# Earlier start of the feed-forward phase: scratch layout, weight loads and first row tiles moved into the tail of the cross-attention phase

A Trainium2 kernel in raw Bass, reviewed for correctness before it was run.

## The reference

~~~python
import numpy as np
import jax
import jax.numpy as jnp
def _softmax(x, axis=-1):
    return jax.nn.softmax(x, axis=axis)
def _gelu(x):
    return jax.nn.gelu(x, approximate=True)
def _silu(x):
    return jax.nn.silu(x)
def _sigmoid(x):
    return jax.nn.sigmoid(x)
def _layernorm(x, axis=-1, eps=1e-05):
    m = jnp.mean(x, axis=axis, keepdims=True)
    v = jnp.var(x, axis=axis, keepdims=True)
    return (x - m) / jnp.sqrt(v + eps)
def _scatter_add(tgt, idx, src, axis=0):
    return tgt.at[idx].add(src)
def _segment_sum(src, seg, n):
    return jax.ops.segment_sum(src, seg, n)
kernel_name = 'mk_decoder_postln_d1_seqx_r4_b71158'
def setup_inputs(seed: int=0):
    np.random.seed(seed)
    _w = jnp.asarray
    def _rec_inputs():
        import jax
        import jax.numpy as jnp
        _rk = jax.random.key(seed)
        x = 7.22e-05 + 1 * jax.random.normal(jax.random.fold_in(_rk, 1), (16, 256, 512), jnp.float32)
        _lenS = 256 - jax.random.randint(jax.random.fold_in(_rk, 7), (16,), 0, max(1, 256 // 4) + 1, jnp.int32)
        _lenS2 = 256 - jax.random.randint(jax.random.fold_in(_rk, 8), (16,), 0, max(1, 256 // 4) + 1, jnp.int32)
        _ctx_2048P = jax.random.normal(jax.random.fold_in(_rk, 11), (16, 16, 512), jnp.float32)
        _ctx_2048c = jax.random.dirichlet(jax.random.fold_in(_rk, 511), 0.3 * jnp.ones((16,), jnp.float32), (16, 256))
        _ctx_2048t = jnp.einsum('bsk,bkd->bsd', _ctx_2048c, _ctx_2048P)
        _ctx_2048t = _ctx_2048t * jax.lax.rsqrt(jnp.mean(jnp.square(_ctx_2048t)) + 1e-12) * 0.953939
        ctx_2048 = 4.13588e-05 + 0.999923 * (_ctx_2048t + 0.3 * jax.random.normal(jax.random.fold_in(_rk, 611), (16, 256, 512), jnp.float32))
        return (x, ctx_2048)
    x, ctx_2048 = _rec_inputs()
    def _L0_attn_setup():
        import jax, jax.numpy as jnp
        import numpy as np
        BATCH, SEQ, D_MODEL, N_HEADS, D_HEAD = (2, 512, 512, 16, 128)
        ATTN_SCALE = np.sqrt(D_HEAD).astype(np.float32)
        IGNORE = jnp.float32(-100000.0)
        key = jax.random.key(seed)
        ks = jax.random.split(key, 5)
        init = 1.0 / np.sqrt(D_MODEL)
        return {'x': jax.random.normal(ks[0], (BATCH, SEQ, D_MODEL), jnp.float32), 'W_Q': jax.random.normal(ks[1], (N_HEADS, D_MODEL, D_HEAD), jnp.float32) * init, 'W_K': jax.random.normal(ks[2], (N_HEADS, D_MODEL, D_HEAD), jnp.float32) * init, 'W_V': jax.random.normal(ks[3], (N_HEADS, D_MODEL, D_HEAD), jnp.float32) * init, 'W_O': jax.random.normal(ks[4], (N_HEADS, D_HEAD, D_MODEL), jnp.float32) * init, 'b_Q': jnp.zeros((N_HEADS, D_HEAD), jnp.float32), 'b_K': jnp.zeros((N_HEADS, D_HEAD), jnp.float32), 'b_V': jnp.zeros((N_HEADS, D_HEAD), jnp.float32), 'b_O': jnp.zeros((D_MODEL,), jnp.float32)}
    _L0_attn_all = _L0_attn_setup()
    _L0_attn_in = {k: v for k, v in _L0_attn_all.items() if k in ('W_Q', 'W_K', 'W_V', 'W_O', 'b_Q', 'b_K', 'b_V', 'b_O')}
    del _L0_attn_all
    def _L0_xattn_setup():
        import jax, jax.numpy as jnp
        import numpy as np
        B, S, DIM, HD = (4, 256, 512, 128)
        H = DIM // HD
        GN_EPS = 0.001
        def _decay_masks(n_heads, seq_len):
            gam = 1.0 - 2.0 ** (-5.0 - jnp.arange(n_heads, dtype=jnp.float32))
            idx = jnp.arange(seq_len, dtype=jnp.float32)
            expo = idx[None, :] - idx[:, None]
            D = jnp.where(expo[None, :, :] <= 0, gam[:, None, None] ** expo[None, :, :], 0.0)
            return D / jnp.sqrt(D.sum(axis=-1))[:, None, :]
        key = jax.random.key(seed)
        ks = jax.random.split(key, 8)
        x = jax.random.normal(ks[0], (B, S, DIM), dtype=jnp.float32)
        k = jax.random.normal(ks[1], (B, S, DIM), dtype=jnp.float32)
        v = jax.random.normal(ks[2], (B, S, DIM), dtype=jnp.float32)
        Wh = jax.random.normal(ks[3], (H, HD, HD), dtype=jnp.float32) / np.sqrt(HD)
        wg_w = jax.random.normal(ks[4], (DIM, DIM), dtype=jnp.float32) / np.sqrt(DIM)
        wo_w = jax.random.normal(ks[5], (DIM, DIM), dtype=jnp.float32) / np.sqrt(DIM)
        gn_gamma = jnp.ones((DIM,), dtype=jnp.float32)
        gn_beta = jnp.zeros((DIM,), dtype=jnp.float32)
        return {'x': x, 'k': k, 'v': v, 'Wh': Wh, 'wg_w': wg_w, 'wo_w': wo_w, 'gn_gamma': gn_gamma, 'gn_beta': gn_beta}
    _L0_xattn_all = _L0_xattn_setup()
    _L0_xattn_in = {k: v for k, v in _L0_xattn_all.items() if k in ('Wh', 'wg_w', 'wo_w', 'gn_gamma', 'gn_beta')}
    del _L0_xattn_all
    def _L0_ffn_setup():
        import jax, jax.numpy as jnp
        import numpy as np
        EPS = 1e-08
        def _quantize(w):
            gamma = jnp.mean(jnp.abs(w))
            return jnp.clip(jnp.round(w / (gamma + EPS)), -1.0, 1.0)
        def _bitlinear(x, w):
            return jnp.matmul(x, _quantize(w).T)
        key = jax.random.key(seed)
        k1, k2, k3, k4 = jax.random.split(key, 4)
        d, h = (512, 1408)
        x = jax.random.normal(k1, (4, 512, d), dtype=jnp.float32)
        w1 = jax.random.normal(k2, (h, d), dtype=jnp.float32)
        w2 = jax.random.normal(k3, (h, d), dtype=jnp.float32)
        w3 = jax.random.normal(k4, (d, h), dtype=jnp.float32)
        return {'x': x, 'w1': w1, 'w2': w2, 'w3': w3}
    _L0_ffn_all = _L0_ffn_setup()
    _L0_ffn_in = {k: v for k, v in _L0_ffn_all.items() if k in ('w1', 'w2', 'w3')}
    del _L0_ffn_all
    return {'x': x, 'ctx_2048': ctx_2048, 'L0_attn_W_Q': _L0_attn_in['W_Q'], 'L0_attn_W_K': _L0_attn_in['W_K'], 'L0_attn_W_V': _L0_attn_in['W_V'], 'L0_attn_W_O': _L0_attn_in['W_O'], 'L0_attn_b_Q': _L0_attn_in['b_Q'], 'L0_attn_b_K': _L0_attn_in['b_K'], 'L0_attn_b_V': _L0_attn_in['b_V'], 'L0_attn_b_O': _L0_attn_in['b_O'], 'L0_xattn_Wh': _L0_xattn_in['Wh'], 'L0_xattn_wg_w': _L0_xattn_in['wg_w'], 'L0_xattn_wo_w': _L0_xattn_in['wo_w'], 'L0_xattn_gn_gamma': _L0_xattn_in['gn_gamma'], 'L0_xattn_gn_beta': _L0_xattn_in['gn_beta'], 'L0_ffn_w1': _L0_ffn_in['w1'], 'L0_ffn_w2': _L0_ffn_in['w2'], 'L0_ffn_w3': _L0_ffn_in['w3']}
def reference(x, ctx_2048, L0_attn_W_Q, L0_attn_W_K, L0_attn_W_V, L0_attn_W_O, L0_attn_b_Q, L0_attn_b_K, L0_attn_b_V, L0_attn_b_O, L0_xattn_Wh, L0_xattn_wg_w, L0_xattn_wo_w, L0_xattn_gn_gamma, L0_xattn_gn_beta, L0_ffn_w1, L0_ffn_w2, L0_ffn_w3):
    import jax
    import jax.numpy as jnp
    def _L0_attn_ref(x, W_Q, W_K, W_V, W_O, b_Q, b_K, b_V, b_O):
        import jax, jax.numpy as jnp
        import numpy as np
        BATCH, SEQ, D_MODEL, N_HEADS, D_HEAD = (2, 512, 512, 16, 128)
        ATTN_SCALE = np.sqrt(D_HEAD).astype(np.float32)
        IGNORE = jnp.float32(-100000.0)
        q = jnp.einsum('bpd,hde->bphe', x, W_Q) + b_Q
        k = jnp.einsum('bpd,hde->bphe', x, W_K) + b_K
        v = jnp.einsum('bpd,hde->bphe', x, W_V) + b_V
        scores = jnp.einsum('bqhe,bkhe->bhqk', q, k) / ATTN_SCALE
        S = x.shape[1]
        causal = jnp.tril(jnp.ones((S, S), bool))
        scores = jnp.where(causal, scores, IGNORE)
        attn = jax.nn.softmax(scores, axis=-1)
        z = jnp.einsum('bkhe,bhqk->bqhe', v, attn)
        out = jnp.einsum('bqhe,hed->bqd', z, W_O) + b_O
        return out
    def _L0_xattn_ref(x, k, v, Wh, wg_w, wo_w, gn_gamma, gn_beta):
        import jax, jax.numpy as jnp
        import numpy as np
        B, S, DIM, HD = (4, 256, 512, 128)
        H = DIM // HD
        GN_EPS = 0.001
        def _decay_masks(n_heads, seq_len):
            gam = 1.0 - 2.0 ** (-5.0 - jnp.arange(n_heads, dtype=jnp.float32))
            idx = jnp.arange(seq_len, dtype=jnp.float32)
            expo = idx[None, :] - idx[:, None]
            D = jnp.where(expo[None, :, :] <= 0, gam[:, None, None] ** expo[None, :, :], 0.0)
            return D / jnp.sqrt(D.sum(axis=-1))[:, None, :]
        b, s, dim = x.shape
        h, hd, _ = Wh.shape
        xh = x.reshape(b, s, h, hd)
        kh = k.reshape(b, s, h, hd)
        vh = v.reshape(b, s, h, hd)
        Q = jnp.einsum('bshd,hde->bshe', xh, Wh)
        K = jnp.einsum('bshd,hde->bshe', kh, Wh)
        V = jnp.einsum('bshd,hde->bshe', vh, Wh)
        scores = jnp.einsum('bshe,bthe->bhst', Q, K) / jnp.sqrt(jnp.float32(hd))
        Dn = _decay_masks(h, s)
        masked = scores * Dn[None, :, :, :]
        A = jnp.maximum(jnp.abs(masked.sum(axis=0)), 1.0)
        O = jnp.einsum('hst,bthe->bshe', A, V).reshape(b, s, dim)
        mu = O.mean(axis=-1, keepdims=True)
        var = O.var(axis=-1, keepdims=True)
        Y = (O - mu) / jnp.sqrt(var + GN_EPS) * gn_gamma + gn_beta
        W = jax.nn.relu(x @ wg_w)
        return W * Y @ wo_w
    def _L0_ffn_ref(x, w1, w2, w3):
        import jax, jax.numpy as jnp
        import numpy as np
        EPS = 1e-08
        def _quantize(w):
            gamma = jnp.mean(jnp.abs(w))
            return jnp.clip(jnp.round(w / (gamma + EPS)), -1.0, 1.0)
        def _bitlinear(x, w):
            return jnp.matmul(x, _quantize(w).T)
        x1 = _bitlinear(x, w1)
        x2 = _bitlinear(x, w2)
        hidden = jax.nn.sigmoid(x1) * x2
        return _bitlinear(hidden, w3)
    x = _layernorm(x + _L0_attn_ref(x, L0_attn_W_Q, L0_attn_W_K, L0_attn_W_V, L0_attn_W_O, L0_attn_b_Q, L0_attn_b_K, L0_attn_b_V, L0_attn_b_O), axis=-1)
    x = _layernorm(x + _L0_xattn_ref(x, ctx_2048, ctx_2048, L0_xattn_Wh, L0_xattn_wg_w, L0_xattn_wo_w, L0_xattn_gn_gamma, L0_xattn_gn_beta), axis=-1)
    x = _layernorm(x + _L0_ffn_ref(x, L0_ffn_w1, L0_ffn_w2, L0_ffn_w3), axis=-1)
    return x
_drawn_inputs = setup_inputs
def setup_inputs(seed=0):
    import zlib
    import numpy as np
    out = dict(_drawn_inputs(seed))
    spreads = {'L0_attn_b_Q': (0.0, 0.1),
     'L0_attn_b_K': (0.0, 0.1),
     'L0_attn_b_V': (0.0, 0.1),
     'L0_attn_b_O': (0.0, 0.1),
     'L0_xattn_gn_gamma': (1.0, 0.2),
     'L0_xattn_gn_beta': (0.0, 0.1)}
    factors = {}
    for name, (base, spread) in spreads.items():
        noise = np.random.default_rng([zlib.crc32(name.encode()), seed]).standard_normal(out[name].shape)
        drawn = base * np.exp(spread * noise) if base else spread * noise
        out[name] = jnp.asarray(drawn.astype(out[name].dtype))
    for name, factor in factors.items():
        out[name] = (out[name] * factor).astype(out[name].dtype)
    return out
~~~

## The kernel before

This version passed the check below.

Parts that the change does not touch are left out, as marked.

~~~python
from contextlib import ExitStack
import concourse.bass as bass
from concourse import mybir
F32 = mybir.dt.float32
F32R = mybir.dt.float32r
ACT = mybir.ActivationFunctionType
ALU = mybir.AluOpType
AX_X = mybir.AxisListType.X
P = 128
BATCH, SEQ, DIM = 16, 256, 512
HEADS, DH = 16, 128
CH = DIM // P
TPB = SEQ // P
TILES = BATCH * TPB
GROUPS, GH = 4, 4
STEPS = BATCH * GH
UNITS = 16
RING = 4
KEYS = P + SEQ
MASKED = -1e30
LN_EPS = 1e-5
GN_EPS = 1e-3
XH = DIM // DH
PAIRS = BATCH // 2
FF = 1408
FC = FF // P
ABS_COLS = DIM * FF // P // (GROUPS * BATCH)
HALVES = (range(0, 2), range(2, 4))
SPLIT_LAST = ((0, 1, 2), (3, 4, 5), (6, 7), (8, 9))
SPLIT_FIRST = ((10, 11), (), (12, 13, 14, 15), ())
SPLIT_BEFORE = range(0, 10)
# ... lines 32 to 77 left out
def decoder_kernel(nc, t, out):
    with ExitStack() as ctx:
        def sb(name, shape, dt=F32, scope=ctx):
            return scope.enter_context(nc.sbuf_tensor(name, shape, dt))
        def sem(name):
            return ctx.enter_context(nc.semaphore(name))
        psum = ctx.enter_context(nc.psum_tensor("psum", [P, 8, 512], F32))
# ... lines 85 to 136 left out
        zeros = sb("zeros", [P, P], F32, cross_1)
        power_all = sb("power_all", [P, TILES, 1], F32, cross_1)
        xq_hi = sb("xq_hi", [P, 2, XH, SEQ], F32R, cross_1)
        xq_lo = sb("xq_lo", [P, 2, XH, SEQ], F32R, cross_1)
# ... lines 141 to 148 left out
        xv_lo = sb("xv_lo", [P, TPB, XH, 2, DH], F32R, cross_2)
        gate = sb("gate", [P, 4, DIM], F32, cross_2)
        y_raw = sb("y_raw", [P, 2, DIM], F32, cross_2)
        wyt_hi = sb("wyt_hi", [P, 2, CH, P], F32R, cross_2)
        wyt_lo = sb("wyt_lo", [P, 2, CH, P], F32R, cross_2)
        gamma = sb("gamma", [P, DIM], F32, cross_2)
        beta = sb("beta", [P, DIM], F32, cross_2)
        wgo_hi = sb("wgo_hi", [P, 2, CH, DIM], F32R, cross_2)
        unsplit = ExitStack()
        wgo_raw = sb("wgo_raw", [P, 2, CH, DIM], F32, unsplit)
        unsplit.close()
        wgo_lo = sb("wgo_lo", [P, 2, CH, DIM], F32R, cross_2)
        cross_2.close()
        cross.close()
        ffn = ExitStack()
        f_raw = sb("f_raw", [P, RING, 512], F32, ffn)
        f_neg = sb("f_neg", [P, 2, 512], F32, ffn)
        f_w = sb("f_w", [P, 3 * FC, 512], F32R, ffn)
        xn2 = sb("xn2", [P, 2, TPB, DIM], F32, ffn)
        xt2_hi = sb("xt2_hi", [P, 2, CH, SEQ], F32R, ffn)
        xt2_lo = sb("xt2_lo", [P, 2, CH, SEQ], F32R, ffn)
        sig = sb("sig", [P, 2, 512], F32, ffn)
        hid = sb("hid", [P, 2, 512], F32, ffn)
        hid_hi = sb("hid_hi", [P, 2, 512], F32R, ffn)
        hid_lo = sb("hid_lo", [P, 2, 512], F32R, ffn)
        y3 = sb("y3", [P, 4, DIM], F32, ffn)
        ffn.close()
        def bias_of(b, kind, h):
            column = (b.hg * 3 + kind) * GH + h
            return bias_all[:, column:column + 1] if isinstance(column, int) else bias_all[:, bass.ds(column, 1)]
        UNIT_V, UNIT_QK, UNIT_O = 0, 4, 12
        def unit_qk(kind, h):
            return UNIT_QK + 2 * h + kind
        s_const = sem("s_const")
        s_primed = sem("s_primed")
        s_wdma = [sem(f"s_wdma{i}") for i in range(RING)]
        s_xdma = [sem(f"s_xdma{i}") for i in range(2)]
# ... lines 186 to 198 left out
        s_fdma = [sem(f"s_fdma{i}") for i in range(RING)]
        names = ("s_bo s_bn s_aggr s_var s_rdev s_mean s_xn s_xt s_xthi s_xtlo s_ctxhi s_ctxlo s_xq s_xqhi s_xqlo s_xs "
                 "s_g s_ghi s_glo s_whsplit s_wh s_araw s_ahi s_alo s_back s_xv s_xvhi s_xvlo s_xo s_gate s_relu "
                 "s_yc s_ys s_wy s_wyt s_wythi s_wytlo s_xout s_res s_gohi s_golo s_abs s_ones "
# ... lines 203 to 210 left out
        def _(sp):
# ... lines 212 to 268 left out
            inner_x(GROUPS - 1, False)
            sp.wait_ge(s_acc, after(GROUPS * TILES))
            for dst, src in ((wx_raw, "w_head"), (decay, "decay")):
                sp.dma_start(dst[:, :, :], t[src]).then_inc(s_const2, 16)
            def load_ctx(n, b):
                if not isinstance(n, int) or n >= 2:
                    sp.wait_ge(s_ctxlo, after(n - 1))
                sp.dma_start(ctx_raw[:, b.slot, :], pick(t["ctxT"].rearrange("b p n -> p b n"), b.index)
                             ).then_inc(s_ctxdma[b.slot], 16)
            def pass_1(b):
                load_ctx(b.index, b)
                if b.first:
                    sp.dma_start(wgo_raw[:, 0, :, :], t["w_gate"]).then_inc(s_wgo[0], 16)
                elif b.last:
                    sp.dma_start(wgo_raw[:, 1, :, :], t["w_out"]).then_inc(s_wgo[1], 16)
            over_batches(sp, pass_1)
            load_ctx(BATCH, Batch(0))
            load_ctx(BATCH + 1, Batch(1))
            sp.wait_ge(s_xs, after(BATCH))
            sp.wait_ge(s_alo, after(1))
            for dst, src in ((gamma, "gamma"), (beta, "beta")):
                sp.dma_start(dst[:, :], t[src]).then_inc(s_gdma, 16)
            with sp.Fori(0, PAIRS - 1) as p:
                load_ctx(2 * p + BATCH + 2, Batch(2, p))
                load_ctx(2 * p + BATCH + 3, Batch(3, p))
            sp.wait_ge(s_res, after(TILES))
            for u in range(3 * FC):
                if u >= RING:
                    sp.wait_ge(s_fw, after(u - RING + 1))
                sp.dma_start(f_raw[:, u % RING, :], t["w_ffn"][u, :, :]).then_inc(s_fdma[u % RING], 16)
            def store(p):
                for k in range(4):
                    sp.wait_ge(s_y3n, after(4 * p + k + 1))
                    sp.dma_start(pick(out, 4 * p + k), y3[:, k, :]).then_inc(s_yout, 16)
            with sp.Fori(0, PAIRS) as p:
                store(p)
            sp.wait_ge(s_yout, after(16 * TILES))
        @block.gpsimd
        def _(pool):
            for group in progress, later:
                for s in group:
                    pool.sem_inc(s, 1)
                pool.sem_inc(s_primed, 1)
            def split_x(b):
                pool.wait_ge(s_xdma[b.slot], (PAIRS * b.hg + b.half + 1) * 16)
                if not b.start:
                    pool.wait_ge(s_k, after(GH * (b.all - 1)))
                hi = x_hi[:, b.slot, :, :].rearrange("p c n -> p (c n)")
# ... lines 317 to 335 left out
            with pool.Fori(1, GROUPS) as hg:
# ... lines 337 to 340 left out
                split_x(Batch(BATCH - 1, 0, hg))
            pool.wait_ge(s_acc, after(GROUPS * TILES))
            for constant, value in ((power_all[:, :, :], -0.5), (power[:, :, :], -0.5),
                                    (ones_r[:, :].bitcast(F32), 1.0), (zeros[:, :], 0.0)):
                nc.gpsimd.memset(constant, value).then_inc(s_ones, 1)
            def inverse_root(n, k, count, out_ap):
                pool.wait_ge(s_var, after(n + 1))
                nc.gpsimd.tensor_tensor(out=out_ap, in0=variance[:, k:k + count, :], in1=power[:, 0:count, :],
                                        op=ALU.pow).then_inc(s_rdev, 1)
            def stat_column(which, tile, count, column):
                st = stats[which][:, tile:tile + count, :] if isinstance(tile, int) else \
# ... lines 352 to 365 left out
            nc.gpsimd.tensor_tensor(out=stats[0][:, :, 1:2], in0=stats[0][:, :, 1:2], in1=power_all[:, :, :],
                                    op=ALU.pow).then_inc(s_rdev, 1)
            def pass_1(b):
                ctx_split(b.index, b)
# ... lines 370 to 390 left out
        def _(pe):
            def mm3(out_ap, left, right, first, last):
                (lh, ll), (rh, rl) = left, right
                pe.matmul(out_ap, lh, rh, start=first, stop=False, skip_group_check=True)
# ... lines 395 to 485 left out
            def transpose_rows(rows, slot, base):
                for c in range(CH):
                    for tt in range(TPB):
                        mm = pe.transpose(bank[base + c // 2][:, c % 2 * SEQ + tt * P:c % 2 * SEQ + (tt + 1) * P],
                                          rows[:, slot, tt, c * P:(c + 1) * P], ident[:, :])
                mm.then_inc(s_xt, 1)
            pe.wait_ge(s_acc, after(GROUPS * TILES))
            pe.wait_ge(s_const2, 32)
            for h in range(XH):
# ... lines 495 to 501 left out
            def cross_rows(b):
                pe.wait_ge(s_xn, after(b.index + 1))
                pe.wait_ge(s_xtlo, after(b.index))
                transpose_rows(xn, b.slot, 0)
# ... lines 506 to 534 left out
            def cross_values(p, j, tt):
                pe.wait_ge(s_ctxlo, after(2 * p + BATCH + j + 1))
                for h in range(XH):
                    c = [x[:, j, h, tt * P:(tt + 1) * P] for x in (ctx_hi, ctx_lo)]
                    w = [x[:, h, :] for x in (wh_hi, wh_lo)]
                    mm = mm3(bank[2 + tt][:, h * DH:(h + 1) * DH], c, w, True, True)
                mm.then_inc(s_xv, 1)
            def rows_2(p, j):
                pe.wait_ge(s_xn, after(2 * p + BATCH + j + 1))
                transpose_rows(xn, j, 0 if isinstance(p, int) and p == 0 else 2)
            def cross_mix(p, st):
                for h in range(XH):
# ... lines 547 to 554 left out
                        pe.matmul(ps, ones_r[:, :], v[0][:, 1, :], start=False, stop=False, skip_group_check=True)
                        mm = pe.matmul(ps, ones_r[:, :], v[1][:, 1, :], start=False, stop=True,
                                       skip_group_check=True)
                mm.then_inc(s_xo, 1)
            def gate_rows(p, k, parts=range(2)):
                pe.wait_ge(s_xtlo, after(2 * p + BATCH + k // 2 + 1))
                if k:
                    pe.wait_ge(s_relu, after(4 * p + k))
                else:
                    pe.wait_ge(s_res, after(4 * p))
                for c in [c for part in parts for c in HALVES[part]]:
                    x = [x[:, k // 2, c, k % 2 * P:(k % 2 + 1) * P] for x in (xt_hi, xt_lo)]
                    mm = mm3(bank[0], x, [x[:, 0, c, :] for x in (wgo_hi, wgo_lo)], c == 0, c == CH - 1)
                if parts[-1] == 1:
                    mm.then_inc(s_gate, 1)
            def turn_wy(p, k):
                pe.wait_ge(s_wy, after(4 * p + k + 1))
                for c in range(CH):
                    mm = pe.transpose(bank[2 + k % 2][:, c * P:(c + 1) * P], gate[:, k, c * P:(c + 1) * P],
                                      ident[:, :])
                mm.then_inc(s_wyt, 1)
            def cross_output(p, k):
                pe.wait_ge(s_wytlo, after(4 * p + k + 1))
                if k == 1:
                    pe.wait_ge(s_relu, after(4 * p + 4))
                elif k:
                    pe.wait_ge(s_res, after(4 * p + k - 1))
                for c in range(CH):
                    mm = mm3(bank[1 - k % 2], [x[:, k % 2, c, :] for x in (wyt_hi, wyt_lo)],
                             [x[:, 1, c, :] for x in (wgo_hi, wgo_lo)], c == 0, c == CH - 1)
                mm.then_inc(s_xout, 1)
# ... lines 586 to 600 left out
            def pass_2(p, more):
# ... lines 602 to 619 left out
                gate_rows(p, 3, [0])
                if more:
                    pe.wait_ge(s_xvlo, after(4 * p + 8))
                turn_wy(p, 0)
                gate_rows(p, 3, [1])
                turn_wy(p, 1)
                pe.wait_ge(s_golo, after(2))
                cross_output(p, 0)
                turn_wy(p, 2)
                cross_output(p, 1)
                turn_wy(p, 3)
                cross_output(p, 2)
                if more:
                    pe.wait_ge(s_wytlo, after(4 * p + 4))
                    rows_2(p + 1, 1)
                cross_output(p, 3)
            with pe.Fori(0, PAIRS - 1) as p:
                pass_2(p, True)
            pass_2(PAIRS - 1, False)
            pe.wait_ge(s_res, after(TILES))
            def rows_3(p, j):
                pe.wait_ge(s_xn, after(2 * p + 2 * BATCH + j + 1))
                transpose_rows(xn2, j, 2 - 2 * j)
            def up(p, f, first):
                if first:
                    pe.wait_ge(s_fw, after(3 * f + 2))
                if f >= 2:
                    pe.wait_ge(s_hid, after(FC * p + f - 1))
                else:
                    pe.wait_ge(s_xtlo, after(2 * p + 2 * BATCH + 2))
                for m in range(2):
                    for c in range(CH):
                        w = f_w[:, 3 * f + m, c * P:(c + 1) * P]
                        for i, x in enumerate((xt2_hi, xt2_lo)):
                            mm = pe.matmul(bank[f % 2 * 2 + m].rearrange("p (j n) -> p j n", j=2), w, x[:, :, c, :],
                                           start=(c == 0 and i == 0), stop=(c == CH - 1 and i == 1),
                                           skip_group_check=True)
                mm.then_inc(s_up, 1)
            def down(p, f, first):
                if first:
                    pe.wait_ge(s_fw, after(3 * f + 3))
                pe.wait_ge(s_hlo, after(FC * p + f + 1))
                if f == 0:
                    pe.wait_ge(s_y3, after(4 * p))
                for k in range(4):
                    for i, x in enumerate((hid_hi, hid_lo)):
                        mm = pe.matmul(bank[4 + k], x[:, f % 2, k * P:(k + 1) * P], f_w[:, 3 * f + 2, :],
                                       start=(f == 0 and i == 0), stop=(f == FC - 1 and i == 1),
                                       skip_group_check=True)
                mm.then_inc(s_down, 1)
            rows_3(0, 0)
            rows_3(0, 1)
            pe.wait_ge(s_thr, after(1))
            def pass_3(p, first, more):
                for f in range(FC):
                    up(p, f, first)
                    if more and f == FC - 1:
                        pe.wait_ge(s_hid, after(FC * p + FC - 1))
                        rows_3(p + 1, 0)
                    if f >= 1:
                        down(p, f - 1, first)
                if more:
                    pe.wait_ge(s_hid, after(FC * p + FC))
                    rows_3(p + 1, 1)
                down(p, FC - 1, first)
            pass_3(0, True, True)
            with pe.Fori(1, PAIRS - 1) as p:
                pass_3(p, False, True)
            pass_3(PAIRS - 1, False, False)
        SCALE = float(DH) ** -0.5
        @block.scalar
        def _(act):
            def split_w(hg, u):
                act.wait_ge(s_wdma[u % RING], (hg * (UNITS // RING) + u // RING + 1) * 16)
                if not isinstance(hg, int) or hg:
                    if u >= UNIT_O:
                        act.wait_ge(s_o, after(hg * TILES))
                    elif UNIT_V <= u < UNIT_V + CH:
                        act.wait_ge(s_v, after(hg * TILES))
                    else:
                        act.wait_ge(s_k, after(hg * STEPS - GH + (u - UNIT_QK) // 2 + 1))
# ... lines 701 to 728 left out
            def sum_abs(b):
                act.wait_ge(s_absdma[b.slot], (PAIRS * b.hg + b.half + 1) * 16)
                for m in range(3):
                    piece = w_abs[:, b.slot, m * ABS_COLS:(m + 1) * ABS_COLS]
# ... lines 733 to 764 left out
            over_groups(act, attend)
            act.wait_ge(s_acc, after(GROUPS * TILES))
            act.wait_ge(s_const2, 32)
            def ctx_split(n, b):
                act.wait_ge(s_ctxdma[b.slot], (n // 2 + 1) * 16 if isinstance(n, int) else
                            (b.half + 1) * 16 if n is b.index else (b.half + 1 + PAIRS) * 16)
                nc.scalar.copy(ctx_hi[:, b.slot, :, :].rearrange("p c n -> p (c n)"), ctx_raw[:, b.slot, :]
                               ).then_inc(s_ctxhi, 1)
            def split_banks(hi, base, done):
                nc.scalar.copy(hi, psum[:, base:base + 2, :]).then_inc(done, 1)
            def xt_split(n, slot, base):
                act.wait_ge(s_xt, after(n + 1))
                split_banks(xt_hi[:, slot, :, :].rearrange("p (a c) n -> p a (c n)", a=2), base, s_xthi)
            def xq_split(b):
# ... lines 779 to 786 left out
            def pass_1(b):
                if not b.start:
                    act.wait_ge(s_xs, after(b.index - 1))
                ctx_split(b.index, b)
                if not b.last:
                    if not b.first:
                        act.wait_ge(s_xq, after(b.index))
                    xt_split(b.next().index, b.next().slot, 0)
                xq_split(b)
                if b.first:
                    wgo_split(0)
            def wgo_split(i):
# ... lines 799 to 802 left out
            ctx_split(BATCH, Batch(0))
            act.wait_ge(s_xq, after(BATCH - 1))
            xt_split(BATCH, 0, 0)
            act.wait_ge(s_xs, after(BATCH))
            ctx_split(BATCH + 1, Batch(1))
            act.wait_ge(s_araw, after(3))
            nc.scalar.copy(a_hi[:, :, :], a_raw[:, :, :]).then_inc(s_ahi, 1)
            def xv_split(p, j, tt):
                act.wait_ge(s_xv, after(4 * p + 2 * j + tt + 1))
                act.wait_ge(s_xo, after(2 * p))
                nc.scalar.copy(xv_hi[:, tt, :, j, :], bank[2 + tt].rearrange("p (h e) -> p h e", h=XH)
                               ).then_inc(s_xvhi, 1)
            def keep_rows(n, rows, j, p):
                act.wait_ge(s_xn, after(n + 1))
                nc.scalar.copy(pick(acc, 4 * p + 2 * j, TPB), rows[:, j, :, :]).then_inc(s_back, 1)
            def relu(p, k):
                act.wait_ge(s_gate, after(4 * p + k + 1))
                act.wait_ge(s_wyt, after(4 * p))
                nc.scalar.activation(gate[:, k, :], bank[0], ACT.Relu).then_inc(s_relu, 1)
            def wyt_split(p, k):
                act.wait_ge(s_wyt, after(4 * p + k + 1))
                act.wait_ge(s_xout, after(4 * p + k - 1) if k else after(4 * p))
                nc.scalar.copy(wyt_hi[:, k % 2, :, :].rearrange("p c n -> p (c n)"), bank[2 + k % 2]
                               ).then_inc(s_wythi, 1)
            for tt in range(TPB):
                xv_split(0, 0, tt)
            keep_rows(BATCH, xn, 0, 0)
            for tt in range(TPB):
                xv_split(0, 1, tt)
            xt_split(BATCH + 1, 1, 0)
            keep_rows(BATCH + 1, xn, 1, 0)
            wgo_split(1)
            def pass_2(p, more):
                if more:
                    for j in range(2):
                        act.wait_ge(s_xv, after(4 * p + 2 * j + 2))
                        ctx_split(2 * p + BATCH + 2 + j, Batch(2 + j, p))
                relu(p, 0)
# ... lines 841 to 846 left out
                    keep_rows(2 * p + BATCH + 2, xn, 0, p + 1)
                relu(p, 2)
                if more:
                    xv_split(p + 1, 1, 0)
                    xv_split(p + 1, 1, 1)
                wyt_split(p, 0)
                relu(p, 3)
                for k in range(1, 4):
                    wyt_split(p, k)
                if more:
                    xt_split(2 * p + BATCH + 3, 1, 2)
                    keep_rows(2 * p + BATCH + 3, xn, 1, p + 1)
            with act.Fori(0, PAIRS - 1) as p:
                pass_2(p, True)
            pass_2(PAIRS - 1, False)
            def xt2_split(p, j):
                act.wait_ge(s_xt, after(2 * p + 2 * BATCH + j + 1))
                split_banks(xt2_hi[:, j, :, :].rearrange("p (a c) n -> p a (c n)", a=2), 2 - 2 * j, s_xthi)
            def hidden(p, f):
                n = FC * p + f
                act.wait_ge(s_up, after(n + 1))
                act.wait_ge(s_hid, after(n - min(f, 1)))
                nc.scalar.activation(sig[:, f % 2, :], bank[f % 2 * 2], ACT.Sigmoid).then_inc(s_sig, 1)
                act.wait_ge(s_hid, after(n + 1))
                act.wait_ge(s_down, after(n - min(f, 1)))
                nc.scalar.copy(hid_hi[:, f % 2, :], hid[:, f % 2, :]).then_inc(s_hhi, 1)
            for j in range(2):
                xt2_split(0, j)
                keep_rows(2 * BATCH + j, xn2, j, 0)
            def pass_3(p, more):
                for f in range(FC):
                    hidden(p, f)
                    if more and f in (6, 7):
                        keep_rows(2 * p + 2 * BATCH + 2 + f - 6, xn2, f - 6, p + 1)
                if more:
                    for j in range(2):
                        xt2_split(p + 1, j)
            with act.Fori(0, PAIRS - 1) as p:
                pass_3(p, True)
            pass_3(PAIRS - 1, False)
        @block.vector
        def _(dve):
# ... lines 889 to 949 left out
            def keep_stats_1(b):
# ... lines 951 to 956 left out
                st = stats[0][:, n:n + TPB, :] if isinstance(n, int) else stats[0][:, bass.ds(n, TPB), :]
                nc.vector.tensor_copy(st, bn[:, 0:TPB, :]).then_inc(s_mean, 1)
            dve.wait_ge(s_primed, 1)
            dve.wait_ge(s_xhi, after(1))
# ... lines 961 to 1006 left out
            keep_stats_1(b)
            dve.wait_ge(s_mean, after(BATCH))
            nc.vector.tensor_scalar(stats[0][:, :, 1:2], stats[0][:, :, 1:2], LN_EPS, None, ALU.add
                                    ).then_inc(s_var, 1)
            def minus(out_ap, a, hi, done):
                nc.vector.tensor_tensor(out=out_ap, in0=a, in1=hi.bitcast(F32), op=ALU.subtract).then_inc(done, 1)
            def row_variance(n, event, lag, k, ins, eps):
                row_stats(n, k, ins)
                dve.wait_ge(s_rdev, after(event + 1 - lag))
                nc.vector.tensor_scalar(variance[:, k:k + len(ins), :], bn[:, k:k + len(ins), 1:2], eps, None, ALU.add
                                        ).then_inc(s_var, 1)
            def sum_stats(which, n, event, lag, tile, k, count):
                row_variance(n, event, lag, k, [pick(acc, tile + i) for i in range(count)], LN_EPS)
                st = stats[which][:, tile:tile + count, :] if isinstance(tile, int) else \
                    stats[which][:, bass.ds(tile, count), :]
                nc.vector.tensor_copy(st[:, :, 0:1], bn[:, k:k + count, 0:1]).then_inc(s_mean, 1)
            def normal_rows(which, tile, rows, slot):
                for tt in range(TPB):
                    st = pick(stats[which], tile + tt)
                    last = nc.vector.tensor_scalar(rows[:, slot, tt, :], pick(acc, tile + tt), st[:, 0:1], st[:, 1:2],
                                                   ALU.subtract, ALU.mult)
                last.then_inc(s_xn, 1)
            def norm_1(b):
                if not b.start:
                    dve.wait_ge(s_xt, after(b.index - 1))
                normal_rows(0, TPB * b.index, xn, b.slot)
            def xt_low(n, slot, base, hi, lo):
                dve.wait_ge(s_xthi, after(n + 1))
                minus(lo[:, slot, :, :].rearrange("p (a c) n -> p a (c n)", a=2), psum[:, base:base + 2, :],
                      hi[:, slot, :, :].rearrange("p (a c) n -> p a (c n)", a=2), s_xtlo)
            def xq_low(b):
                dve.wait_ge(s_xqhi, after(b.index + 1))
                minus(xq_lo[:, b.slot, :, :].rearrange("p (a h) n -> p a (h n)", a=2), psum[:, 2:4, :],
                      xq_hi[:, b.slot, :, :].rearrange("p (a h) n -> p a (h n)", a=2), s_xqlo)
            dve.wait_ge(s_rdev, after(1))
            norm_1(Batch(0))
            norm_1(Batch(1))
# ... lines 1044 to 1060 left out
            def pass_1(b):
# ... lines 1062 to 1064 left out
                if isinstance(b.index, int) and b.index >= BATCH - 2:
                    dve.wait_ge(s_xt, after(b.index + 1))
                    normal_rows(0, TPB * b.slot, xn, b.slot)
                else:
# ... lines 1069 to 1079 left out
            def norm_2(p, j):
                n = 2 * p + j
                dve.wait_ge(s_xt, after(n + BATCH - 1))
                dve.wait_ge(s_back, after(n - 1))
                normal_rows(0, TPB * n, xn, j)
            def xv_low(p, j, tt):
                dve.wait_ge(s_xvhi, after(4 * p + 2 * j + tt + 1))
                minus(xv_lo[:, tt, :, j, :], bank[2 + tt].rearrange("p (h e) -> p h e", h=XH),
                      xv_hi[:, tt, :, j, :], s_xvlo)
            xt_low(BATCH, 0, 0, xt_hi, xt_lo)
            dve.wait_ge(s_ahi, after(1))
            minus(a_lo[:, :, :], a_raw[:, :, :], a_hi[:, :, :], s_alo)
            for tt in range(TPB):
                xv_low(0, 0, tt)
            for tt in range(TPB):
                xv_low(0, 1, tt)
            xt_low(BATCH + 1, 1, 0, xt_hi, xt_lo)
            dve.wait_ge(s_gdma, 32)
            N1 = TILES
            S1 = 1
            def group(p, k):
                return psum[:, 4 + 2 * (k % 2):6 + 2 * (k % 2), :].rearrange(
                    "p a (h j e) -> p (a h) j e", h=2, j=2)[:, :, k // 2, :]
            def group_stats(p, k):
                dve.wait_ge(s_xo, after(2 * p + k % 2 + 1))
                row_variance(8 * p + N1 + k, 8 * p + S1 + k, 2, 2 + k % 2, [group(p, k)], GN_EPS)
            def group_norm(p, k):
                y = y_raw[:, k % 2, :]
                nc.vector.scalar_tensor_tensor(out=y.rearrange("p (h e) -> p h e", h=XH), in0=group(p, k),
                                               scalar=bn[:, 2 + k % 2, 0:1],
                                               in1=gamma[:, :].rearrange("p (h e) -> p h e", h=XH),
                                               op0=ALU.subtract, op1=ALU.mult).then_inc(s_yc, 1)
                dve.wait_ge(s_yc, after(4 * p + k + 1))
                dve.wait_ge(s_rdev, after(8 * p + S1 + k + 1))
                nc.vector.scalar_tensor_tensor(out=y, in0=y, scalar=rdev[:, k % 2, 0:1], in1=beta[:, :],
                                               op0=ALU.mult, op1=ALU.add).then_inc(s_ys, 1)
            def gated(p, k):
                dve.wait_ge(s_relu, after(4 * p + k + 1))
                dve.wait_ge(s_ys, after(4 * p + k + 1))
                nc.vector.tensor_tensor(out=gate[:, k, :], in0=gate[:, k, :], in1=y_raw[:, k % 2, :],
                                        op=ALU.mult).then_inc(s_wy, 1)
            def wyt_low(p, k):
                dve.wait_ge(s_wythi, after(4 * p + k + 1))
                minus(wyt_lo[:, k % 2, :, :].rearrange("p c n -> p (c n)"), bank[2 + k % 2],
                      wyt_hi[:, k % 2, :, :].rearrange("p c n -> p (c n)"), s_wytlo)
            def residual(p, k):
                tile = 4 * p + k
                dve.wait_ge(s_back, after(2 * p + k // 2 + 1))
                dve.wait_ge(s_xout, after(tile + 1))
                a = pick(acc, tile)
                nc.vector.tensor_tensor(out=a, in0=bank[1 - k % 2], in1=a, op=ALU.add).then_inc(s_res, 1)
                dve.wait_ge(s_res, after(tile + 1))
                sum_stats(1, 8 * p + N1 + 4 + k, 8 * p + S1 + 4 + k, 2, tile, k % 2, 1)
            def pass_2(p, more):
# ... lines 1134 to 1143 left out
                group_stats(p, 2)
                if more:
                    xt_low(2 * p + BATCH + 2, 0, 2, xt_hi, xt_lo)
                group_stats(p, 3)
                group_norm(p, 2)
                if more:
                    xv_low(p + 1, 1, 0)
                    xv_low(p + 1, 1, 1)
                group_norm(p, 3)
                wyt_low(p, 0)
                gated(p, 2)
                if more:
                    norm_2(p + 1, 1)
                wyt_low(p, 1)
                gated(p, 3)
                residual(p, 0)
                wyt_low(p, 2)
                residual(p, 1)
                wyt_low(p, 3)
                residual(p, 2)
                if more:
                    xt_low(2 * p + BATCH + 3, 1, 2, xt_hi, xt_lo)
                residual(p, 3)
            with dve.Fori(0, PAIRS - 1) as p:
                pass_2(p, True)
            pass_2(PAIRS - 1, False)
            N2, S2 = 3 * TILES, 1 + 2 * TILES
            def norm_3(p, j):
                n = 2 * p + j
                if not (isinstance(p, int) and p == 0):
                    dve.wait_ge(s_xt, after(n + 2 * BATCH - 1))
                    dve.wait_ge(s_back, after(n + BATCH - 1))
                else:
                    dve.wait_ge(s_rdev, after(S2))
                    dve.wait_ge(s_mean, after(BATCH + TILES))
                normal_rows(1, TPB * n, xn2, j)
            norm_3(0, 0)
            norm_3(0, 1)
            def ternary(u):
                m = u % 3
                dve.wait_ge(s_fdma[u % RING], (u // RING + 1) * 16)
                nc.vector.tensor_scalar(f_neg[:, u % 2, :], f_raw[:, u % RING, :], thr[:, 1, m:m + 1], None,
                                        ALU.is_lt).then_inc(s_neg, 1)
                dve.wait_ge(s_neg, after(u + 1))
                nc.vector.scalar_tensor_tensor(out=f_w[:, u, :], in0=f_raw[:, u % RING, :],
                                               scalar=thr[:, 0, m:m + 1], in1=f_neg[:, u % 2, :],
                                               op0=ALU.is_gt, op1=ALU.subtract).then_inc(s_fw, 1)
            def hidden(p, f):
                n = FC * p + f
                dve.wait_ge(s_sig, after(n + 1))
                dve.wait_ge(s_hhi, after(n - min(f, 1)))
                nc.vector.tensor_tensor(out=hid[:, f % 2, :], in0=bank[f % 2 * 2 + 1], in1=sig[:, f % 2, :],
                                        op=ALU.mult).then_inc(s_hid, 1)
            def hidden_low(p, f):
                dve.wait_ge(s_hhi, after(FC * p + f + 1))
                minus(hid_lo[:, f % 2, :], hid[:, f % 2, :], hid_hi[:, f % 2, :], s_hlo)
            def last_sums(p):
                dve.wait_ge(s_down, after(FC * p + FC))
                dve.wait_ge(s_yout, after(64 * p))
                for k in range(4):
                    dve.wait_ge(s_back, after(2 * p + BATCH + k // 2 + 1))
                    nc.vector.tensor_tensor(out=y3[:, k, :], in0=bank[4 + k], in1=pick(acc, 4 * p + k), op=ALU.add
                                            ).then_inc(s_y3, 1)
            def last_stats(p, k):
                dve.wait_ge(s_y3, after(4 * p + k + 2))
                row_variance(4 * p + N2 + k, 2 * p + S2 + k // 2, 2, k, [y3[:, k + i, :] for i in range(2)], LN_EPS)
            def last_rows(p, k):
                dve.wait_ge(s_rdev, after(2 * p + S2 + k // 2 + 1))
                for i in range(k, k + 2):
                    nc.vector.tensor_scalar(y3[:, i, :], y3[:, i, :], bn[:, i, 0:1], rdev[:, i, 0:1],
                                            ALU.subtract, ALU.mult).then_inc(s_y3n, 1)
            xt_low(2 * BATCH, 0, 2, xt2_hi, xt2_lo)
            xt_low(2 * BATCH + 1, 1, 0, xt2_hi, xt2_lo)
            def pass_3(p, first, more):
                if first:
                    for u in range(3):
                        ternary(u)
                for f in range(FC):
                    if first and f + 1 < FC:
                        for m in range(3):
                            ternary(3 * (f + 1) + m)
                    hidden(p, f)
                    hidden_low(p, f)
                    if not first and f < 4:
                        (last_stats, last_rows)[f // 2](p - 1, f % 2 * 2)
                    if more and f in (4, 5):
                        norm_3(p + 1, f - 4)
                if more:
                    for j in range(2):
                        xt_low(2 * p + 2 * BATCH + 2 + j, j, 2 - 2 * j, xt2_hi, xt2_lo)
                last_sums(p)
            pass_3(0, True, True)
            with dve.Fori(1, PAIRS - 1) as p:
                pass_3(p, False, True)
            pass_3(PAIRS - 1, False, False)
            for step in last_stats, last_rows:
                for k in range(0, 4, 2):
                    step(PAIRS - 1, k)
def kernel(**inputs):
    import numpy as _np
# ... lines 1244 to 1290 left out
    for name, a in arrays.items():
        a = _np.ascontiguousarray(a)
        feed[f"in_{name}"] = a
        t[name] = nc.dram_tensor(f"in_{name}", a.shape, _mybir.dt.from_np(a.dtype), kind="ExternalInput").ap()
    out = nc.dram_tensor("out_0", (BATCH, SEQ, DIM), F32, kind="ExternalOutput").ap()
# ... lines 1296 to 1299 left out
~~~

## The change

The change hides the start of the feed-forward phase under the last trip of cross-attention. The feed-forward buffers needed first are placed over the context buffers, which are dead once the last `cross_values` has run. Weight loads can then begin at that point, and the first pair of row tiles is normalised, transposed and split while the last `cross_output` and `residual` steps finish. The first three weight chunks are also made ternary before the second row tile's low part is formed.

~~~diff
--- before.py
+++ after.py
@@ -161,14 +161,14 @@
         cross_2.close()
         cross.close()
         ffn = ExitStack()
         f_raw = sb("f_raw", [P, RING, 512], F32, ffn)
+        xn2 = sb("xn2", [P, 2, TPB, DIM], F32, ffn)
         f_neg = sb("f_neg", [P, 2, 512], F32, ffn)
-        f_w = sb("f_w", [P, 3 * FC, 512], F32R, ffn)
-        xn2 = sb("xn2", [P, 2, TPB, DIM], F32, ffn)
+        sig = sb("sig", [P, 2, 512], F32, ffn)
         xt2_hi = sb("xt2_hi", [P, 2, CH, SEQ], F32R, ffn)
         xt2_lo = sb("xt2_lo", [P, 2, CH, SEQ], F32R, ffn)
-        sig = sb("sig", [P, 2, 512], F32, ffn)
+        f_w = sb("f_w", [P, 3 * FC, 512], F32R, ffn)
         hid = sb("hid", [P, 2, 512], F32, ffn)
         hid_hi = sb("hid_hi", [P, 2, 512], F32R, ffn)
         hid_lo = sb("hid_lo", [P, 2, 512], F32R, ffn)
         y3 = sb("y3", [P, 4, DIM], F32, ffn)
@@ -290,9 +290,9 @@
                 sp.dma_start(dst[:, :], t[src]).then_inc(s_gdma, 16)
             with sp.Fori(0, PAIRS - 1) as p:
                 load_ctx(2 * p + BATCH + 2, Batch(2, p))
                 load_ctx(2 * p + BATCH + 3, Batch(3, p))
-            sp.wait_ge(s_res, after(TILES))
+            sp.wait_ge(s_xv, after(4 * PAIRS))
             for u in range(3 * FC):
                 if u >= RING:
                     sp.wait_ge(s_fw, after(u - RING + 1))
                 sp.dma_start(f_raw[:, u % RING, :], t["w_ffn"][u, :, :]).then_inc(s_fdma[u % RING], 16)
@@ -566,8 +566,11 @@
                     x = [x[:, k // 2, c, k % 2 * P:(k % 2 + 1) * P] for x in (xt_hi, xt_lo)]
                     mm = mm3(bank[0], x, [x[:, 0, c, :] for x in (wgo_hi, wgo_lo)], c == 0, c == CH - 1)
                 if parts[-1] == 1:
                     mm.then_inc(s_gate, 1)
+            def rows_3(p, j):
+                pe.wait_ge(s_xn, after(2 * p + 2 * BATCH + j + 1))
+                transpose_rows(xn2, j, 2 - 2 * j)
             def turn_wy(p, k):
                 pe.wait_ge(s_wy, after(4 * p + k + 1))
                 for c in range(CH):
                     mm = pe.transpose(bank[2 + k % 2][:, c * P:(c + 1) * P], gate[:, k, c * P:(c + 1) * P],
@@ -631,16 +634,15 @@
                 cross_output(p, 2)
                 if more:
                     pe.wait_ge(s_wytlo, after(4 * p + 4))
                     rows_2(p + 1, 1)
+                else:
+                    pe.wait_ge(s_wytlo, after(4 * PAIRS))
+                    rows_3(0, 0)
                 cross_output(p, 3)
             with pe.Fori(0, PAIRS - 1) as p:
                 pass_2(p, True)
             pass_2(PAIRS - 1, False)
-            pe.wait_ge(s_res, after(TILES))
-            def rows_3(p, j):
-                pe.wait_ge(s_xn, after(2 * p + 2 * BATCH + j + 1))
-                transpose_rows(xn2, j, 2 - 2 * j)
             def up(p, f, first):
                 if first:
                     pe.wait_ge(s_fw, after(3 * f + 2))
                 if f >= 2:
@@ -666,9 +668,9 @@
                         mm = pe.matmul(bank[4 + k], x[:, f % 2, k * P:(k + 1) * P], f_w[:, 3 * f + 2, :],
                                        start=(f == 0 and i == 0), stop=(f == FC - 1 and i == 1),
                                        skip_group_check=True)
                 mm.then_inc(s_down, 1)
-            rows_3(0, 0)
+            pe.wait_ge(s_res, after(TILES))
             rows_3(0, 1)
             pe.wait_ge(s_thr, after(1))
             def pass_3(p, first, more):
                 for f in range(FC):
@@ -814,8 +816,11 @@
                                ).then_inc(s_xvhi, 1)
             def keep_rows(n, rows, j, p):
                 act.wait_ge(s_xn, after(n + 1))
                 nc.scalar.copy(pick(acc, 4 * p + 2 * j, TPB), rows[:, j, :, :]).then_inc(s_back, 1)
+            def xt2_split(p, j):
+                act.wait_ge(s_xt, after(2 * p + 2 * BATCH + j + 1))
+                split_banks(xt2_hi[:, j, :, :].rearrange("p (a c) n -> p a (c n)", a=2), 2 - 2 * j, s_xthi)
             def relu(p, k):
                 act.wait_ge(s_gate, after(4 * p + k + 1))
                 act.wait_ge(s_wyt, after(4 * p))
                 nc.scalar.activation(gate[:, k, :], bank[0], ACT.Relu).then_inc(s_relu, 1)
@@ -858,11 +863,8 @@
                     keep_rows(2 * p + BATCH + 3, xn, 1, p + 1)
             with act.Fori(0, PAIRS - 1) as p:
                 pass_2(p, True)
             pass_2(PAIRS - 1, False)
-            def xt2_split(p, j):
-                act.wait_ge(s_xt, after(2 * p + 2 * BATCH + j + 1))
-                split_banks(xt2_hi[:, j, :, :].rearrange("p (a c) n -> p a (c n)", a=2), 2 - 2 * j, s_xthi)
             def hidden(p, f):
                 n = FC * p + f
                 act.wait_ge(s_up, after(n + 1))
                 act.wait_ge(s_hid, after(n - min(f, 1)))
@@ -1099,8 +1101,19 @@
             S1 = 1
             def group(p, k):
                 return psum[:, 4 + 2 * (k % 2):6 + 2 * (k % 2), :].rearrange(
                     "p a (h j e) -> p (a h) j e", h=2, j=2)[:, :, k // 2, :]
+            def norm_3(p, j):
+                n = 2 * p + j
+                if isinstance(p, int) and p == 0:
+                    if j == 0:
+                        dve.wait_ge(s_xv, after(4 * PAIRS))
+                        dve.wait_ge(s_rdev, after(1 + 8))
+                        dve.wait_ge(s_mean, after(BATCH + 4))
+                else:
+                    dve.wait_ge(s_xt, after(n + 2 * BATCH - 1))
+                    dve.wait_ge(s_back, after(n + BATCH - 1))
+                normal_rows(1, TPB * n, xn2, j)
             def group_stats(p, k):
                 dve.wait_ge(s_xo, after(2 * p + k % 2 + 1))
                 row_variance(8 * p + N1 + k, 8 * p + S1 + k, 2, 2 + k % 2, [group(p, k)], GN_EPS)
             def group_norm(p, k):
@@ -1155,31 +1168,26 @@
                 if more:
                     norm_2(p + 1, 1)
                 wyt_low(p, 1)
                 gated(p, 3)
+                if not more:
+                    norm_3(0, 0)
                 residual(p, 0)
                 wyt_low(p, 2)
                 residual(p, 1)
+                if not more:
+                    norm_3(0, 1)
                 wyt_low(p, 3)
                 residual(p, 2)
                 if more:
                     xt_low(2 * p + BATCH + 3, 1, 2, xt_hi, xt_lo)
+                else:
+                    xt_low(2 * BATCH, 0, 2, xt2_hi, xt2_lo)
                 residual(p, 3)
             with dve.Fori(0, PAIRS - 1) as p:
                 pass_2(p, True)
             pass_2(PAIRS - 1, False)
             N2, S2 = 3 * TILES, 1 + 2 * TILES
-            def norm_3(p, j):
-                n = 2 * p + j
-                if not (isinstance(p, int) and p == 0):
-                    dve.wait_ge(s_xt, after(n + 2 * BATCH - 1))
-                    dve.wait_ge(s_back, after(n + BATCH - 1))
-                else:
-                    dve.wait_ge(s_rdev, after(S2))
-                    dve.wait_ge(s_mean, after(BATCH + TILES))
-                normal_rows(1, TPB * n, xn2, j)
-            norm_3(0, 0)
-            norm_3(0, 1)
             def ternary(u):
                 m = u % 3
                 dve.wait_ge(s_fdma[u % RING], (u // RING + 1) * 16)
                 nc.vector.tensor_scalar(f_neg[:, u % 2, :], f_raw[:, u % RING, :], thr[:, 1, m:m + 1], None,
@@ -1211,14 +1219,12 @@
                 dve.wait_ge(s_rdev, after(2 * p + S2 + k // 2 + 1))
                 for i in range(k, k + 2):
                     nc.vector.tensor_scalar(y3[:, i, :], y3[:, i, :], bn[:, i, 0:1], rdev[:, i, 0:1],
                                             ALU.subtract, ALU.mult).then_inc(s_y3n, 1)
-            xt_low(2 * BATCH, 0, 2, xt2_hi, xt2_lo)
+            for u in range(3):
+                ternary(u)
             xt_low(2 * BATCH + 1, 1, 0, xt2_hi, xt2_lo)
             def pass_3(p, first, more):
-                if first:
-                    for u in range(3):
-                        ternary(u)
                 for f in range(FC):
                     if first and f + 1 < FC:
                         for m in range(3):
                             ternary(3 * (f + 1) + m)
~~~

## The check

The check is the build for the chip, then a run in the instruction-level simulator with its race detector on. The run must end, and the outputs must be finite and agree with the reference within bounds. The ways it can end:

A. it passes
B. a data race: two accesses to the same memory (SBUF, PSUM or DRAM) that nothing orders, a PSUM bank conflict among them
C. a semaphore race: a wait that different increments can meet, or an increment or clear that is not ordered with a wait and can change what the wait sees
D. deadlock or hang: instructions wait on each other for ever, whether the build finds the cycle, the simulator stops, or the run times out
E. NaN or inf turns up in an output or on the way
F. wrong values: finite, but they differ from the reference by more than the check allows
G. a read of memory that was never written or still holds another tile's data, or an access out of bounds
H. the build refuses the kernel: no space, an operand or instruction that the hardware rules do not allow, or a check of the builder such as low-precision accumulation
I. the chip stops the program with an error

## The review, before the run

**SBUF overlay.** The new offsets are f_raw 0–8 KiB, xn2 8–16, f_neg 16–20, sig 20–24, xt2_hi 24–32, xt2_lo 32–40 and f_w 40–106. The total is unchanged. The `cross` layout is not shown, but 24 KiB matches three 8 KiB context buffers.
- f_raw and xn2 are gated by `wait_ge(s_xv, after(4 * PAIRS))`. `cross_values` increments `s_xv` 4 times before the loop and 4 times in each of 7 trips, so 32 is exactly the last one. Each `cross_values` waited on `s_ctxlo`, so the raw, hi and lo context reads are covered.
- f_w is written only after `residual(7, 3)`, which waits for the last `s_xout`. All PE reads of wyt and wgo are then over.
- xt2 slot 0 is written while `cross_output(7, 3)` may still run. That step reads only wyt and wgo, which lie in `cross_2` behind `cross`. This is safe if `cross` is at least 40 KiB, which is likely.

**PSUM.** `rows_3(0, 0)` writes banks 2 and 3 after `wait_ge(s_wytlo, after(4 * PAIRS))`, so both readers of the last turned tile are done. `cross_output(7, 3)` meanwhile uses bank 0. `rows_3(0, 1)` writes banks 0 and 1 after `s_res` reaches TILES. `up` waits for both `s_xtlo` counts. The bank × quadrant rule of the Trainium skill (PSUM — Partial Sum Buffer) is kept.

**Deadlock.** DVE's `xt_low(2 * BATCH, ...)` needs ACT's split, which needs `rows_3(0, 0)`. That needs `wyt_low(7, 3)` and `norm_3(0, 0)`, both earlier on DVE. `cross_output(7, 3)` needs `residual(7, 1)`, also earlier. `ternary(0..2)` needs only DMAs that nothing blocks. There is no cycle.

**Counts.** `s_xn` is 32 before `norm_3(0, 0)`, and `rows_3(0, 0)` waits for 33. `s_xt` and `s_xthi` follow the same numbering.

**Statistics.** The old `norm_3(0, 0)` waited for `s_rdev` at `after(S2)`, S2 = 65, which covers every Pool inverse root of pass 2. The new one waits for `after(1 + 8)`. That is enough for tiles 0–3 (events 5–8), but other code may have leaned on the old wait.

- Later `norm_3` reads of `stats[1]`: tiles 4–7 are events 13–16. `residual(7, 3)` itself waits for `after(63)`, so these are covered. From `norm_3(2, ...)` on, `last_rows(0, 2)` has already waited for `after(67)`. Safe.
- Means on the same engine: the `s_mean` wait shrinks to BATCH + 4, but many later DVE self-waits follow each copy. Safe with in-order completion.
- `variance` slots: `residual(7, 3)` is event 8·7 + 1 + 4 + 3 = 64 and writes slot 1, which Pool reads in its event 64. The next DVE write of slot 1 is `last_stats(0, 0)`, in trip p = 1 at f = 0. It is event 65 and writes `variance[:, 0:2]`. Its guard is `dve.wait_ge(s_rdev, after(event + 1 - lag))` with lag 2, so `after(64)`, which proves only events 0–63. Event 64's read of slot 1 is not covered. Lag 2 is right inside each phase, because slots alternate there. At the seam, one event covers both slots that the two preceding events used singly.

Another route from Pool's event 64 to that DVE write would close this. Between the two, DVE waits on `s_fdma`, `s_neg`, `s_xthi`, `s_sig`, `s_hhi`, `s_xt`, `s_back`, `s_down`, `s_yout`, `s_y3` and its own statistics semaphores. Their producers are SP DMAs, ACT, PE and DVE. None of these visibly waits on `s_rdev` after event 64. `last_stats(0, 2)` does wait for `after(65)`, but one step too late. Before the change, `after(S2)` supplied the edge.

In time the Pool read finishes a whole feed-forward trip earlier, so values should be right. Only a detector that orders by the counts waited for would object. One that credits a wait with every increment already made would not.

**Numerics.** The arithmetic is unchanged, and no uninitialised read was found.

The least trusted place is the first `last_stats` write of `variance` after the removed `after(S2)` wait.

Chances: A 24, B 66, C 2, D 3, E 1, F 1, G 2, H 1, I 0.

Forecast: B.

## The result

The version failed with a data race.

~~~text
RaceCondition: Single-core race (core 0)
WRITE(variance) without proper synchronization with prior op READ(variance) which is Pool instruction #266, but this WRITE is only synchronized with Pool instructions through #265.
Prior Instruction I-1043 :  PL TensorTensor wait:S[s_var]>=66 out=[dt.float32@stats1_set+63:[[64, 128], [1, 1]]] in=[dt.float32@variance_set+1:[[4, 128], [1, 1]], dt.float32@power_set:[[2, 128], [1, 1]]] op=AluOpType.pow  update:S[s_rdev]++1
Current Instruction I-9006 : DVE TensorScalarPtr wait:S[s_rdev]>=R[DVE_tmp_9003] out=[dt.float32@variance_set:[[4, 128], [1, 2]]] in=[dt.float32@bn_set+1:[[8, 128], [2, 2]], 0.00001] op0=AluOpType.add reverse0=False op1=AluOpType.bypass reverse1=False apply_transpose=False is_tensor_scalar_addr=False is_scalar_tensor_tensor=False is_tensor_tensor_scan=False negate_second_output=False  update:S[s_var]++1
~~~

## The repair

A later version passed the same check. Against the failing version:

~~~diff
--- before.py
+++ after.py
@@ -1232,18 +1232,19 @@
                     hidden_low(p, f)
                     if not first and f < 4:
                         (last_stats, last_rows)[f // 2](p - 1, f % 2 * 2)
                     if more and f in (4, 5):
                         norm_3(p + 1, f - 4)
                 if more:
                     for j in range(2):
                         xt_low(2 * p + 2 * BATCH + 2 + j, j, 2 - 2 * j, xt2_hi, xt2_lo)
                 last_sums(p)
+            dve.wait_ge(s_rdev, after(S2))
             pass_3(0, True, True)
             with dve.Fori(1, PAIRS - 1) as p:
                 pass_3(p, False, True)
             pass_3(PAIRS - 1, False, False)
             for step in last_stats, last_rows:
                 for k in range(0, 4, 2):
                     step(PAIRS - 1, k)
 def kernel(**inputs):
     import numpy as _np
~~~

## Why

**The fault.** Pool reads a `variance` slot that DVE later overwrites, and no wait that remains in DVE's path before that write covers the read.

The writer's guard is in `row_variance`: `dve.wait_ge(s_rdev, after(event + 1 - lag))`. The function then writes `variance[:, k:k + len(ins), :]`. Pool's `inverse_root` reads the slot and increments `s_rdev`. With lag 2, the guard for event e covers Pool's events 0 to e − 2.

That suits `residual`, which uses one slot per event and alternates slots with `k % 2`. In the last trip of cross-attention (p = 7):
- `residual(7, 2)` is event 8·7 + 1 + 4 + 2 = 63, in slot 0.
- `residual(7, 3)` is event 64, in slot 1.

The next `row_variance` call is `last_stats(0, 0)`, reached in trip p = 1 of `dve.Fori(1, PAIRS - 1)` at f = 0. Its event is S2 = 65 and it writes slots 0 and 1 together. The guard is `after(64)`, which covers events 0 to 63. Slot 1 needs event 64 as well, so the guard is one count short.

The message fits each part of this:
- **The read:** it is a `pow` from `variance_set+1`, which is slot 1. It writes `stats1_set+63` in rows of 64, which is tile 31, column 1. It waits for `S[s_var]>=66`, which is event 64 if `after(n)` is n + 1. The helper's body is not printed, but the priming increment on Pool agrees.
- **The write:** it covers two elements from the start of `variance_set` and adds 0.00001, which is `LN_EPS`. Its wait takes the count from a register, as it would inside a `Fori`. That is `last_stats(p - 1, 0)`. By the guard only trip p = 1 falls short: at p = 2 the guard is `after(66)`, which covers event 64.
- **The gap:** the write is synchronized "through #265" and the read is #266, a shortfall of one Pool instruction.

Before the change, the first `norm_3(0, 0)` stood after `pass_2(PAIRS - 1, False)` and held `dve.wait_ge(s_rdev, after(S2))`. That is `after(65)`, which covers events 0 to 64. Its evident use was the statistics for `xn2`, but it also ordered the reuse of slot 1. The change moved `norm_3(0, 0)` into the last trip and cut the wait to `after(1 + 8)`. That is enough for tiles 0 to 3, but it no longer supplies the second edge.

**The repair.** It adds one line, `dve.wait_ge(s_rdev, after(S2))`, before `pass_3(0, True, True)`. DVE then passes only after Pool has completed event 64, so every later write of `variance` follows that read. This is a real ordering edge and not a silenced check. It adds no cycle: event 64 needs the `s_var` increment of `residual(7, 3)`, which stands earlier in DVE's own code.

Everything else in the change is kept by the version that passed: the new buffer order, the `s_xv` gates, the moved `rows_3`, `xt2_split` and `xt_low`, and the earlier `ternary` calls. None of these is the cause. The smaller `s_mean` wait also stayed.

**Not settled.** The failing run does not show whether its values would have been right. Raising the guard of `last_stats` alone would be another way to restore the edge (not run).

## On a chip

By the code the order is not guaranteed on a chip either: a late Pool read would take the new value of slot 1 and give tile 31 a finite but wrong inverse root. Harm looks unlikely, because DVE runs the whole of `pass_3(0, True, True)` between `residual(7, 3)` and that write, while Pool's event 64 is ready as soon as `residual(7, 3)` has written its variance. This rests on the code alone; nothing was run on a chip.

## The review in hindsight

The review found the fault and chose the right letter. The deciding step was to look for what else had leaned on the removed `after(S2)` wait, and then to number the events per slot: `residual(7, 3)` is event 64 in slot 1, and `last_stats(0, 0)` is event 65 writing both slots with "lag 2, so `after(64)`, which proves only events 0–63".

It then listed the semaphores DVE waits on between the two accesses and found no other visible route back from Pool. That closed the gap which would have made the short guard harmless.

It left open whether the detector orders by the count waited for or credits increments already made. The message settles that: it names the write as synchronized only through #265, so it goes by the waited count. The prediction that the values should be right remains not run.

## What to carry to other kernels

When a wait is moved earlier or lowered to what its own reader needs, list every later reuse of a buffer that the old, larger count also ordered, and recount each one. A lag guard such as `after(event + 1 - lag)` covers the last read of a slot only when that read belongs to an event at least `lag` back. At a seam between phases, where one event starts to cover slots that two events used singly, work out the needed count for each slot. A long stretch of work between two accesses is not an ordering edge, neither on a chip nor for a checker that goes by the counts waited for.
